# A change to a kernel

A Trainium2 kernel in raw Bass. Each change is traced through the code before it is run; then its result is given, and at the end why.

## The inputs

From the reference program:

~~~python
kernel_name = 'mk_recurrent_d1_jaxref_r8_b9789c'
_drawn_inputs = setup_inputs
def setup_inputs(seed: int=0):
    np.random.seed(seed)
    _w = jnp.asarray
    def _L0_attn_setup():
        import jax, jax.numpy as jnp
        import numpy as np
        import math
        B, T, D_IN, D_OUT = (2, 256, 512, 512)
        N_HEADS, N_KV = (32, 8)
        HEAD_DIM = D_OUT // N_HEADS
        GROUP_SIZE = N_HEADS // N_KV
        ROPE_BASE = 500000.0
        CTX = 256
        def _rope_tables(head_dim, base, seq_len):
            inv_freq = 1.0 / base ** (jnp.arange(0, head_dim, 2, dtype=jnp.float32) / head_dim)
            t = jnp.arange(seq_len, dtype=jnp.float32)
            freqs = jnp.einsum('i,j->ij', t, inv_freq)
            return (jnp.cos(freqs), jnp.sin(freqs))
        def _apply_rope(x, cos, sin):
            x1, x2 = jnp.split(x, 2, axis=-1)
            c = cos[None, None]
            s = sin[None, None]
            return jnp.concatenate([x1 * c - x2 * s, x1 * s + x2 * c], axis=-1)
        key = jax.random.key(seed)
        ks = jax.random.split(key, 5)
        scale = 0.02
        return {'x': jax.random.normal(ks[0], (B, T, D_IN), dtype=jnp.float32), 'Wq': jax.random.normal(ks[1], (D_IN, D_OUT), dtype=jnp.float32) * scale, 'Wk': jax.random.normal(ks[2], (D_IN, N_KV * HEAD_DIM), dtype=jnp.float32) * scale, 'Wv': jax.random.normal(ks[3], (D_IN, N_KV * HEAD_DIM), dtype=jnp.float32) * scale, 'Wo': jax.random.normal(ks[4], (D_OUT, D_OUT), dtype=jnp.float32) * scale}
    _L0_attn_in = _L0_attn_setup()
    def _L0_ffn_setup():
        import jax, jax.numpy as jnp
        import numpy as np
        GROUP_SIZE = 128
        THRESHOLD = 0.5
        EPS = 1e-08
        def ternary_quantize_groupwise(w):
            out_f, in_f = w.shape
            num_groups = in_f // GROUP_SIZE
            g = w.reshape(out_f, num_groups, GROUP_SIZE)
            scale = jnp.maximum(jnp.mean(jnp.abs(g), axis=-1, keepdims=True), EPS)
            w_norm = g / scale
            q = jnp.where(w_norm > THRESHOLD, 1.0, jnp.where(w_norm < -THRESHOLD, -1.0, 0.0))
            return (q * scale).reshape(out_f, in_f)
        key = jax.random.key(seed)
        k1, k2 = jax.random.split(key)
        x = jax.random.normal(k1, (2, 256, 512), dtype=jnp.float32)
        weight = jax.random.normal(k2, (512, 512), dtype=jnp.float32)
        return {'x': x, 'weight': weight}
    _L0_ffn_in = _L0_ffn_setup()
    _d = {'L0_attn_x': _L0_attn_in['x'], 'L0_attn_Wq': _L0_attn_in['Wq'], 'L0_attn_Wk': _L0_attn_in['Wk'], 'L0_attn_Wv': _L0_attn_in['Wv'], 'L0_attn_Wo': _L0_attn_in['Wo'], 'L0_ffn_weight': _L0_ffn_in['weight']}
    _x0 = _d['L0_attn_x']
    _d['L0_attn_x'] = jax.random.normal(jax.random.fold_in(jax.random.key(seed), 1), (1, 1024, 512), dtype=_x0.dtype)
    del _x0
    return _d
def setup_inputs(seed=0):
    import zlib
    import numpy as np
    out = dict(_drawn_inputs(seed))
    spreads = {}
    factors = {}
    for name, (base, spread) in spreads.items():
        noise = np.random.default_rng([zlib.crc32(name.encode()), seed]).standard_normal(out[name].shape)
        drawn = base * np.exp(spread * noise) if base else spread * noise
        out[name] = jnp.asarray(drawn.astype(out[name].dtype))
    for name, factor in factors.items():
        out[name] = (out[name] * factor).astype(out[name].dtype)
    return out
~~~

## The kernel

This version passes the check below.

~~~python
from contextlib import ExitStack
import numpy as np
import concourse.bass as bass
from concourse import mybir
F32 = mybir.dt.float32
BF16 = mybir.dt.bfloat16
ALU = mybir.AluOpType
ACT = mybir.ActivationFunctionType
AX = mybir.AxisListType
P = 128
D = 512
DC = D // P
T = 1024
NT = T // P
NH = 32
NG = 8
HG = NH // NG
HD = D // NH
HALF = HD // 2
QK = D + NG * HD
QKV = QK + NG * HD
QKH = NH + NG
NPROD = 6
KS = NPROD * HD
KM = KS + 3
QUANT = 128
NQ = D // QUANT
THRESHOLD = 0.5
SCALE_EPS = 1e-8
LN_EPS = 1e-5
SM_SCALE = 1.0 / float(np.sqrt(HD))
LOWEST = -3.0e38
ROPE_BASE = 500000.0
SPAN = 512 // P
NB = NT // SPAN
Q_SLOT = (0, 0, 0, 1, 1, 2)
K_SLOT = (0, 1, 2, 0, 1, 0)
TURN_BANKS = (0, 5)
EARLY_BANK = 0
Z_BANKS = (5, 1)
PROJ_BANKS = (1, 3)
STACK_BANKS = (6, 7)
SCORE_BANKS = (0, 1, 2)
MAX_BANKS = (3, 4, 7)
ACC_BANK = 5
SMALL_BANK = 6
MERGE_BANK = 3
OUT_BANKS = (4, 7)
PROBS = 3
PAIRS = [(b, kt) for b in range(NB) for kt in range(SPAN * (b + 1))]
def queries(b, kt):
    return min(SPAN, SPAN * (b + 1) - kt) * P
FIXED = 0.12
SCORE_TIME = [queries(*pair) / 512 + FIXED for pair in PAIRS for _ in range(HG)]
GROUP_TIME = sum(SCORE_TIME)
BLOCK_START = [sum(SCORE_TIME[:PAIRS.index((b, 0)) * HG]) for b in range(NB)]
MAX_SHARE = (1.0, 1.05, 1.0, 1.0, 1.0, 1.0, 1.0, 1.0)
ROW_LAG = (3.53, 3.53, 4.53, 4.53, 3.53, 3.53, 4.53, 3.53)
VALUE_LAG = (4, 6, 4, 4, 4, 5, 5, 4, 4, 5, 4, 4)
DRAIN_LAG = 0.05
TURN_LAG = (5.5, 4.5)
SLACK = 0.75
LEAD = GROUP_TIME - BLOCK_START[-1] + ROW_LAG[-1] + SLACK
def score_start(i):
    again, i = divmod(i, len(SCORE_TIME))
    return again * GROUP_TIME + sum(SCORE_TIME[:i])
def max_chunks(s):
    return [(half, j) for half in range(s // SPAN + 1) for j in range(HG)]
def chunks_before(s):
    return sum(len(max_chunks(r)) for r in range(s))
CHUNKS = chunks_before(NT)
def attention_steps():
    steps = []
    cost = {(s, half, j): (min(s + 1 - half * SPAN, SPAN) * P / 0.96 + 70) * MAX_SHARE[s]
            for s in range(NT) for half, j in max_chunks(s)}
    whole, at = sum(cost.values()), 0.0
    for (s, half, j), c in cost.items():
        steps.append((at / whole * GROUP_TIME - LEAD, "max", (s, half, j)))
        at += c
        if (half, j) == max_chunks(s)[-1]:
            steps.append((at / whole * GROUP_TIME - LEAD, "split", (s,)))
            steps.append((at / whole * GROUP_TIME - LEAD + ROW_LAG[s], "row", (s,)))
    for n, (b, kt) in enumerate(PAIRS):
        for j in range(HG):
            steps.append((score_start(n * HG + j), "score", (b, kt, j)))
        if kt >= SPAN * b:
            steps.append((score_start((n + 1) * HG) - 0.01, "mask", (b, kt)))
        at = score_start((n + 1) * HG + VALUE_LAG[n]) - 0.01
        steps.append((at, "value", (b, kt)))
        if kt == SPAN * (b + 1) - 1:
            steps.append((at + DRAIN_LAG, "drain", (b,)))
            steps.append((at + DRAIN_LAG + TURN_LAG[b], "turn", (b,)))
        if b == NB - 1 and kt % SPAN == SPAN - 1:
            steps.append((at + 0.02 - GROUP_TIME, "load", (kt // SPAN,)))
    return sorted(steps, key=lambda x: x[0])
STEPS = attention_steps()
def steps_within(start, stop, spans, more=()):
    found = [(time + GROUP_TIME * dg, dg, kind, args) for dg in spans for time, kind, args in STEPS
             if start <= time + GROUP_TIME * dg < stop]
    found += [(time, 0, kind, args) for time, kind, args in more if start <= time < stop]
    return [x[1:] for x in sorted(found, key=lambda x: x[0])]
def time_of(kind, s):
    return next(time for time, k, args in STEPS if k == kind and args == (s,))
FIRST_TURN = time_of("drain", 0) + 4
PARTS = [(t, 0, DC) for t in range(SPAN)] + [(t, 0, DC - 1) for t in range(SPAN, NT)]
PARTS += [(t, DC - 1, DC) for t in range(SPAN, NT)]
PART_STEP = (2.9, 0.6)
PART_LAG = 3.0
PART_START = [FIRST_TURN + 0.3 + i * PART_STEP[0] for i in range(NT)]
PART_START += [time_of("turn", 1) + 0.3 + i * PART_STEP[1] for i in range(SPAN)]
TAIL = [(FIRST_TURN, "turn", (0,))]
for _k, _at in enumerate(PART_START):
    _next = PART_START[min(_k + 1, len(PARTS) - 1)]
    TAIL += [(_at, "merge", (_k,)), (min(_next, _at + PART_LAG) + 0.05, "finish", (_k,))]
def last_part(t):
    return max(k for k, part in enumerate(PARTS) if part[0] == t)
EARLY_HALVES = ((0, 0), (1, 0), (2, 0), (3, 0), (4, 0), (4, 1), (5, 0), (5, 1), (6, 0))
WITH_PROJECTION = {5: 1, 6: 3, 7: 5}
WITH_LINEAR = {0: 0, 1: 2, 2: 4, 3: 6, 4: 7, 5: 8}
PROJECTION_SLOTS = ((), (0,), (1,), (2,), (3, 4))
LINEAR_SLOTS = ((0,), (1,), (2,), (3,), (4,))
def complete(half):
    return half[0] // SPAN == half[1]
def early_portion(n):
    s, half = EARLY_HALVES[n]
    turned = n >= 2 and complete(EARLY_HALVES[n - 2])
    slots = [[("row", (EARLY_HALVES[n - 2][0],))] if turned else []]
    slots += [[("max", (s, half, j))] for j in range(HG)]
    if complete((s, half)):
        slots[-1].append(("split", (s,)))
    return slots
EARLY = [early_portion(n) for n in range(len(EARLY_HALVES))]
EARLY_STEPS = [step for portion in EARLY for slot in portion for step in slot]
PROLOGUE = [x for x in steps_within(-GROUP_TIME, 0, (0,)) if x[1:] not in EARLY_STEPS]
FIRST_BODY = steps_within(0, GROUP_TIME, (0, 1))
BODY = steps_within(0, GROUP_TIME, (-1, 0, 1))
LAST_BODY = steps_within(0, GROUP_TIME, (-1, 0), TAIL)
del LAST_BODY[max(i for i, step in enumerate(LAST_BODY) if step == (0, "turn", (0,)))]
EPILOGUE = steps_within(GROUP_TIME, 2 * GROUP_TIME, (0,), TAIL)
def issued_before(kind, at, per_group):
    return sum(time + GROUP_TIME * dg < at for dg in (-1, 0, 1) for time, k, _ in STEPS if k == kind) - per_group
def attention(eng, steps):
    def walk(plan, g):
        for dg, kind, args in plan:
            if kind in steps:
                steps[kind](g + dg, *args)
    walk(FIRST_BODY, 0)
    with eng.Fori(1, NG - 1) as g:
        walk(BODY, g)
    walk(LAST_BODY, NG - 1)
    walk(EPILOGUE, NG - 1)
def early(steps, portion, slots=range(HG + 1)):
    if portion is not None:
        for slot in slots:
            for kind, args in EARLY[portion][slot]:
                if kind in steps:
                    steps[kind](0, *args, early=True)
def prologue(steps, linear=None):
    for i, (_, kind, args) in enumerate(PROLOGUE):
        if linear and i in (0, len(PROLOGUE) // 2):
            linear(NT - 2 + (i > 0))
        if kind in steps:
            steps[kind](0, *args)
def wait(eng, sem, value):
    if not isinstance(value, int) or value > 0:
        eng.wait_ge(sem, value)
def pass_waits(eng, sem):
    eng.sem_inc(sem, 1)
def attn_block(ap):
    return bass.AP(ap.tensor, ap.offset, [ap.ap[0], [D, SPAN], [HD, HG], [1, HD]])
def build(nc, x, wq, wk, wv, wo, weight, rope_cos, rope_sin, out):
    with ExitStack() as ctx:
        def sb(name, shape, dt=F32):
            return ctx.enter_context(nc.sbuf_tensor(name, shape, dt))
        def sem(name):
            return ctx.enter_context(nc.semaphore(name))
        x_sb = sb("x_sb", [P, NT, D])
        xn = sb("xn", [P, 2, D])
        xnT = sb("xnT", [P, DC, T])
        w_qkv = sb("w_qkv", [P, DC, QKV])
        probs = sb("probs", [P, PROBS, HG, 512])
        room = probs[:, :, :, :].rearrange("p b h n -> p (b h n)")
        sizes = (DC * D, D, D, QK, QK, QK, QK)
        starts = [sum(sizes[:i]) for i in range(len(sizes))]
        w_lin, w_pos, w_neg, rope_a, rope_b, roped, rest = [room[:, a:a + n] for a, n in zip(starts, sizes)]
        w_lin = w_lin.rearrange("p (c d) -> p c d", c=DC)
        w_linT = sb("w_linT", [P, DC, D])
        w_out = w_linT
        cos_sb = sb("cos_sb", [P, NT, HD])
        sin_sb = sb("sin_sb", [P, NT, HD])
        gate = sb("gate", [P, NT, D])
        qst = sb("qst", [KM, NH * T], BF16)
        kst = sb("kst", [KM, NG * T], BF16)
        v_all = sb("v_all", [P, NG * NT * HD])
        v_grp = sb("v_grp", [P, NT, 2 * HD])
        ident = sb("ident", [P, P])
        ident_b = sb("ident_b", [P, P], BF16)
        causal = sb("causal", [P, SPAN * P])
        stats = sb("stats", [P, NT, 6])
        mean_var = sb("mean_var", [P, NT, 2])
        var_eps = sb("var_eps", [P, NT])
        std = sb("std", [P, NT])
        rstd = sb("rstd", [P, NT])
        q_sum = sb("q_sum", [P, DC * NQ])
        q_scale = sb("q_scale", [P, DC * NQ])
        q_above = sb("q_above", [P, DC * NQ])
        q_below = sb("q_below", [P, DC * NQ])
        parts = sb("parts", [P, 2, QKH, NPROD, HD], BF16)
        seen_early = sb("seen_early", [P, 512])
        tanh_z = sb("tanh_z", [P, 2, D])
        top = sb("top", [P, 2, 2, HG])
        top_rest = sb("top_rest", [P, 2, HG])
        top_parts = sb("top_parts", [P, 2, HG, 3], BF16)
        seen = w_qkv[:, 0:3, 0:D]
        drained = w_qkv[:, 0:2, D:QKV]
        rden = sb("rden", [P, 2, SPAN, HG])
        attn = xnT[:, :, :].rearrange("p c t -> p (c t)")
        attnT = w_qkv[:, 0:2, 0:D]
        gated = w_qkv[:, 2:4, 0:D]
        bank = ctx.enter_context(nc.psum_tensor("bank", [P, 8, 512], F32))
        banks_flat = bank[:, :, :].rearrange("p b n -> p (b n)")
        x_in = [sem(f"x_in{t}") for t in range(NT)]
        wqkv_in, wout_in, wlin_in, rope_in, out_done = map(sem, ("wqkv_in", "wout_in", "wlin_in", "rope_in", "out_done"))
        zeroed, ident_ready, causal_ready, ones_ready = map(sem, ("zeroed", "ident_ready", "causal_ready", "ones_ready"))
        stats_done, mean_done, eps_done, std_done, rstd_done, xn_done = map(
            sem, ("stats_done", "mean_done", "eps_done", "std_done", "rstd_done", "xn_done"))
        quant_step, signs_done, quant_done = map(sem, ("quant_step", "signs_done", "quant_done"))
        turned, turn_copied, qkv_done = map(sem, ("turned", "turn_copied", "qkv_done"))
        rope_done, roped_done, high_done, rest_done, mid_done, low_done = map(
            sem, ("rope_done", "roped_done", "high_done", "rest_done", "mid_done", "low_done"))
        stacked, stack_out_a, stack_out_v = map(sem, ("stacked", "stack_out_a", "stack_out_v"))
        z_done, tanh_done, gate_done = map(sem, ("z_done", "tanh_done", "gate_done"))
        max_scored, max_taken, split_step, row_turned, row_placed = map(
            sem, ("max_scored", "max_taken", "split_step", "row_turned", "row_placed"))
        v_loaded, scored, exp_done, masked, valued, acc_drained, acc_turned, rden_done, divided = map(
            sem, ("v_loaded", "scored", "exp_done", "masked", "valued", "acc_drained", "acc_turned", "rden_done", "divided"))
        pool_passed, dve_passed = sem("pool_passed"), sem("dve_passed")
        merged, merge_copied, projected, gated_done, summed = map(
            sem, ("merged", "merge_copied", "projected", "gated_done", "summed"))
        def q_rows(p1, g, j, s, n=1):
            return qst[0:p1, bass.ds((g * HG + j) * T + s * P, n * P)]
        def k_rows(p1, g, kt, n=1):
            return kst[0:p1, bass.ds(g * T + kt * P, n * P)]
        def tile_no(g, s):
            return g * NT + s
        def pair_no(g, b, kt):
            return g * len(PAIRS) + PAIRS.index((b, kt))
        def chunk_no(g, s, half, j):
            return g * CHUNKS + chunks_before(s) + half * HG + j
        def heads(ap):
            return ap.rearrange("p (h d) -> p h d", d=HD)
        def z_bank(t):
            return Z_BANKS[(t + 1) % 2 if t >= DC else 0]
        def stack_src(n, b):
            flat = bank[0:KS, STACK_BANKS[n % 2], :].bitcast(BF16)
            return flat.rearrange("p (h n) -> p h n", h=8)
        def stack_dst(t, b):
            to, first = (qst, 8 * b) if b < NH // 8 else (kst, 0)
            return to[0:KS, :].rearrange("p (h t) -> p h t", t=T)[:, first:first + 8, t * P:(t + 1) * P]
        block = ctx.enter_context(nc.Block())
        @block.sync
        def _(sp):
            x_rows = x.rearrange("a (t p) d -> p (a t) d", p=P)
            for t in range(2):
                sp.dma_start(x_sb[:, t, :], x_rows[:, t, :]).then_inc(x_in[t], 16)
            sp.dma_start(w_qkv[:, :, 0:D], wq.rearrange("(c p) n -> p c n", p=P)).then_inc(wqkv_in, 16)
            for t in range(2, 4):
                sp.dma_start(x_sb[:, t, :], x_rows[:, t, :]).then_inc(x_in[t], 16)
            sp.dma_start(w_lin[:, :, :], weight.rearrange("(c p) n -> p c n", p=P)).then_inc(wlin_in, 16)
            for t in range(4, NT):
                sp.dma_start(x_sb[:, t, :], x_rows[:, t, :]).then_inc(x_in[t], 16)
            sp.wait_ge(z_done, NT)
            sp.dma_start(w_out[:, :, :], wo.rearrange("(c p) n -> p c n", p=P)).then_inc(wout_in, 16)
            out_rows = out.rearrange("a (t p) d -> p (a t) d", p=P)
            for t in range(NT):
                sp.wait_ge(summed, last_part(t) + 1)
                sp.dma_start(out_rows[:, t, :], x_sb[:, t, :]).then_inc(out_done, 16)
            sp.wait_ge(out_done, 16 * NT)
        @block.gpsimd
        def _(pool):
            pool.memset(v_grp[:, :, HD:2 * HD], 1.0).then_inc(ones_ready, 1)
            for m in (ident, ident_b, causal):
                pool.memset(m[:, :], 0.0).then_inc(zeroed, 1)
            pool.wait_ge(zeroed, 3)
            for m in (ident, ident_b):
                pool.affine_select(out=m[:, :], in_=m[:, :], compare_op=ALU.not_equal, fill=1.0, base=0,
                                   pattern=[[-1, P]], channel_multiplier=1).then_inc(ident_ready, 1)
            last_tile = causal[:, (SPAN - 1) * P:SPAN * P]
            pool.affine_select(out=last_tile, in_=last_tile, compare_op=ALU.is_ge, fill=LOWEST, base=0,
                               pattern=[[-1, P]], channel_multiplier=1).then_inc(causal_ready, 1)
            pool.wait_ge(causal_ready, 1)
            pool.memset(kst[KS:KM, :], 1.0).then_inc(ones_ready, 1)
            pool.wait_ge(ones_ready, 2)
            def quantise(c):
                pool.wait_ge(signs_done, c + 1)
                pool.tensor_tensor(w_lin[:, c, :], w_pos[:, :], w_neg[:, :], ALU.subtract).then_inc(quant_done, 1)
            def split(g, s, early=False):
                n = tile_no(g, s)
                pool.wait_ge(max_taken, chunk_no(g, s, *max_chunks(s)[-1]) + 1)
                wait(pool, row_turned, n - 1)
                pass_waits(pool, pool_passed)
                t0, t1 = top[:, s % 2, s // SPAN, :], top_rest[:, s % 2, :]
                part = [top_parts[:, s % 2, :, i] for i in range(3)]
                pool.tensor_scalar(part[0], t0, -1.0, None, ALU.mult).then_inc(split_step, 1)
                pool.wait_ge(split_step, n * 5 + 1)
                pool.tensor_tensor(t1, t0, part[0], ALU.add).then_inc(split_step, 1)
                pool.wait_ge(split_step, n * 5 + 2)
                pass_waits(pool, pool_passed)
                pool.tensor_scalar(part[1], t1, -1.0, None, ALU.mult).then_inc(split_step, 1)
                pool.wait_ge(split_step, n * 5 + 3)
                pool.tensor_tensor(t1, t1, part[1], ALU.add).then_inc(split_step, 1)
                pool.wait_ge(split_step, n * 5 + 4)
                pass_waits(pool, pool_passed)
                pool.tensor_scalar(part[2], t1, -1.0, None, ALU.mult).then_inc(split_step, 1)
            first = {"split": split}
            for t in range(NT):
                early(first, WITH_PROJECTION.get(t))
                pool.wait_ge(rope_done, t + 1)
                if t >= 1:
                    pool.wait_ge(high_done, t)
                pool.tensor_tensor(roped[:, :], rope_a[:, :], rope_b[:, :], ALU.add).then_inc(roped_done, 1)
                if t < DC:
                    quantise(t)
                early(first, WITH_LINEAR.get(t - DC))
                pool.wait_ge(mid_done, t + 1)
                stk = parts[:, t % 2]
                pool.tensor_tensor(stk[:, 0:NH, 5, :], heads(rest[:, 0:D]), stk[:, 0:NH, 3, :], ALU.subtract)
                pool.tensor_tensor(stk[:, NH:QKH, 2, :], heads(rest[:, D:QK]), stk[:, NH:QKH, 1, :],
                                   ALU.subtract).then_inc(low_done, 1)
            for t in (DC, DC + 1):
                early(first, WITH_LINEAR[t])
            def load(g, half):
                wait(pool, valued, pair_no(g - 1, NB - 1, (half + 1) * SPAN - 1) + 1)
                n = SPAN * HD
                pool.tensor_copy(v_grp[:, half * SPAN:(half + 1) * SPAN, 0:HD],
                                 heads(v_all[:, bass.ds(g * (2 * n) + half * n, n)])).then_inc(v_loaded, 1)
            def mask(g, b, kt):
                n = pair_no(g, b, kt)
                pool.wait_ge(exp_done, (n + 1) * HG)
                pass_waits(pool, pool_passed)
                at = 512 - queries(b, kt)
                p = probs[:, PAIRS.index((b, kt)) % PROBS, :, at:at + P]
                pool.affine_select(out=p, in_=p, compare_op=ALU.is_ge, fill=0.0, base=0,
                                   pattern=[[0, HG], [1, P]], channel_multiplier=-1).then_inc(masked, 1)
            steps = {"split": split, "load": load, "mask": mask}
            pool.wait_ge(rope_done, NT)
            prologue(steps)
            attention(pool, steps)
        @block.scalar
        def _(act):
            for w, lo, hi in ((wk, D, QK), (wv, QK, QKV)):
                act.dma_start(w_qkv[:, :, lo:hi], w.rearrange("(c p) n -> p c n", p=P)).then_inc(wqkv_in, 16)
            for sbuf, dram in ((cos_sb, rope_cos), (sin_sb, rope_sin)):
                act.dma_start(sbuf[:, :, :], dram).then_inc(rope_in, 16)
            def deviation(t):
                act.wait_ge(eps_done, t + 1)
                act.activation(std[:, t:t + 1], var_eps[:, t:t + 1], ACT.Sqrt).then_inc(std_done, 1)
            turn_count = 0
            def turn_out(dst):
                nonlocal turn_count
                act.wait_ge(turned, turn_count + 1)
                src = bank[:, TURN_BANKS[turn_count % 2], :].rearrange("p (c n) -> p c n", c=DC)
                act.activation(dst, src, ACT.Copy).then_inc(turn_copied, 1)
                turn_count += 1
            def x_out(t):
                turn_out(xnT[:, :, t * P:(t + 1) * P])
            def high(t):
                act.wait_ge(roped_done, t + 1)
                if t >= 2:
                    act.wait_ge(stacked, QKH // 8 * (t - 1))
                stk = parts[:, t % 2]
                q, k = heads(roped[:, 0:D]).unsqueeze(2), heads(roped[:, D:QK]).unsqueeze(2)
                act.activation(stk[:, 0:NH, 0:3, :], q.broadcast_to([P, NH, 3, HD]), ACT.Copy)
                act.activation(stk[:, NH:QKH, 0:4:3, :], k.broadcast_to([P, NG, 2, HD]), ACT.Copy)
                act.activation(stk[:, NH:QKH, 5:6, :], k, ACT.Copy).then_inc(high_done, 1)
            def stack_batch_out(t, b):
                n = t * (QKH // 8) + b
                if n % 2 == 0:
                    act.wait_ge(stacked, n + 1)
                    act.activation(stack_dst(t, b), stack_src(n, b), ACT.Copy).then_inc(stack_out_a, 1)
            def stack_out(t, portion, slots):
                for b in range(QKH // 8):
                    if b > 1 or t >= DC - 1:
                        stack_batch_out(t, b)
                    early(first, portion, slots[b])
            def z_tanh(t):
                act.wait_ge(z_done, t + 1)
                if t >= 2:
                    act.wait_ge(gate_done, t - 1)
                act.activation(tanh_z[:, t % 2, :], bank[:, z_bank(t), :], ACT.Tanh, scale=0.5).then_inc(tanh_done, 1)
            def place_rows(g, s, early=False):
                act.wait_ge(row_turned, tile_no(g, s) + 1)
                to = qst[KS:KM, bass.ds(g * (HG * T), HG * T)].rearrange("p (h t) -> p h t", h=HG)
                rows = bank[KS:KM, EARLY_BANK if early else SMALL_BANK, 0:HG * P // 2].bitcast(BF16).rearrange("p (h t) -> p h t", h=HG)
                act.activation(to[:, :, s * P:(s + 1) * P], rows, ACT.Copy).then_inc(row_placed, 1)
            first = {"row": place_rows}
            act.wait_ge(ones_ready, 1)
            act.activation(std[:, NT - 1:NT], v_grp[:, 0, HD:HD + 1], ACT.Sqrt)
            deviation(0)
            deviation(1)
            x_out(0)
            x_out(1)
            deviation(2)
            deviation(3)
            for t in range(NT):
                if t >= 2:
                    stack_out(t - 2, WITH_PROJECTION.get(t), PROJECTION_SLOTS)
                if t == 0:
                    x_out(2)
                if t <= NT - 4:
                    x_out(t + 3)
                if 1 <= t <= DC:
                    turn_out(w_linT[:, :, (t - 1) * P:t * P])
                early(first, WITH_LINEAR.get(t - DC))
                if t + 4 < NT:
                    deviation(t + 4)
                if 1 <= t < DC:
                    stack_batch_out(t - 1, 0)
                    stack_batch_out(t - 1, 1)
                high(t)
                if t >= DC:
                    z_tanh(t - DC)
            for t in (NT - 2, NT - 1):
                stack_out(t, WITH_LINEAR[t - 2], LINEAR_SLOTS)
                z_tanh(t - 2)
            def exponential(g, b, kt, j):
                n, i = pair_no(g, b, kt), PAIRS.index((b, kt))
                act.wait_ge(scored, n * HG + j + 1)
                if j == 0:
                    wait(act, valued, n + 1 - PROBS)
                w = queries(b, kt)
                act.activation(probs[:, i % PROBS, j, 512 - w:512], bank[:, SCORE_BANKS[(i * HG + j) % 3], 0:w],
                               ACT.Exp, scale=SM_SCALE).then_inc(exp_done, 1)
            def drain(g, b):
                act.wait_ge(valued, pair_no(g, b, SPAN * (b + 1) - 1) + 1)
                wait(act, acc_turned, g * NB + b)
                act.activation(drained, bank[:, ACC_BANK, :].rearrange("p (a n) -> p a n", a=2), ACT.Copy).then_inc(acc_drained, 1)
            steps = {"score": exponential, "row": place_rows, "drain": drain}
            prologue(steps, z_tanh)
            attention(act, steps)
        @block.vector
        def _(dve):
            def normalise(t):
                dve.wait_ge(x_in[t], 16)
                dve.bn_stats(stats[:, t, :], x_sb[:, t, :]).then_inc(stats_done, 1)
                dve.wait_ge(stats_done, t + 1)
                dve.bn_aggr(mean_var[:, t, :], stats[:, t, :]).then_inc(mean_done, 1)
                dve.wait_ge(mean_done, t + 1)
                dve.tensor_scalar(var_eps[:, t:t + 1], mean_var[:, t, 1:2], LN_EPS, None, ALU.add).then_inc(eps_done, 1)
                dve.wait_ge(std_done, t + 1)
                dve.reciprocal(rstd[:, t:t + 1], std[:, t:t + 1]).then_inc(rstd_done, 1)
                dve.wait_ge(rstd_done, t + 1)
                if t >= 2:
                    dve.wait_ge(turned, x_turns_before(t - 2) + 1)
                dve.tensor_scalar(xn[:, t % 2, :], x_sb[:, t, :], mean_var[:, t, 0:1], rstd[:, t:t + 1],
                                  ALU.subtract, ALU.mult).then_inc(xn_done, 1)
            def quantise(c):
                if c >= 1:
                    dve.wait_ge(quant_done, c)
                for i in range(NQ):
                    n, cols = c * NQ + i, slice(i * QUANT, (i + 1) * QUANT)
                    dve.tensor_scalar(w_pos[:, cols], w_lin[:, c, cols], q_above[:, n:n + 1], q_scale[:, n:n + 1],
                                      ALU.is_gt, ALU.mult)
                    last = dve.tensor_scalar(w_neg[:, cols], w_lin[:, c, cols], q_below[:, n:n + 1],
                                             q_scale[:, n:n + 1], ALU.is_lt, ALU.mult)
                last.then_inc(signs_done, 1)
            def maximum(g, s, half, j, early=False):
                n, c = tile_no(g, s), chunk_no(g, s, half, j)
                dve.wait_ge(max_scored, c + 1)
                if (half, j) == (0, 0):
                    wait(dve, split_step, (n - 1) * 5)
                i = (chunks_before(s) + half * HG + j) % 3
                b = EARLY_BANK if early else MAX_BANKS[i]
                tiles = s + 1 - half * SPAN
                to = top[:, s % 2, half, j:j + 1]
                if tiles > SPAN:
                    dve.tensor_reduce(to, bank[:, b, :], AX.X, ALU.max).then_inc(max_taken, 1)
                    return
                start = LOWEST
                if half:
                    dve.wait_ge(max_taken, chunk_no(g, s, 0, j) + 1)
                    start = top[:, s % 2, 0, j:j + 1]
                pass_waits(dve, dve_passed)
                w = tiles * P
                to_see = seen_early[:, 0:w] if early else seen[:, i, 0:w]
                dve.tensor_tensor_reduce(to_see, bank[:, b, 0:w], causal[:, SPAN * P - w:], 1.0, start,
                                         ALU.add, ALU.max, to).then_inc(max_taken, 1)
            for t in range(4):
                normalise(t)
            dve.wait_ge(wlin_in, 16)
            dve.tensor_reduce(q_sum[:, :], w_lin[:, :, :].rearrange("p c (n k) -> p (c n) k", k=QUANT), AX.X, ALU.add,
                              apply_absolute_value=True).then_inc(quant_step, 1)
            dve.wait_ge(quant_step, 1)
            dve.tensor_scalar(q_scale[:, :], q_sum[:, :], 1.0 / QUANT, SCALE_EPS, ALU.mult, ALU.max).then_inc(quant_step, 1)
            dve.wait_ge(quant_step, 2)
            dve.tensor_scalar(q_above[:, :], q_scale[:, :], THRESHOLD, None, ALU.mult).then_inc(quant_step, 1)
            dve.tensor_scalar(q_below[:, :], q_scale[:, :], -THRESHOLD, None, ALU.mult).then_inc(quant_step, 1)
            dve.wait_ge(quant_step, 4)
            def rotate(t):
                dve.wait_ge(qkv_done, t + 1)
                b = PROJ_BANKS[t % 2] * 512
                qk = heads(banks_flat[:, b:b + QK])
                a, r = heads(rope_a[:, :]), heads(rope_b[:, :])
                def over_heads(table, lo, hi):
                    return table[:, t, lo:hi].unsqueeze(1).broadcast_to([P, QKH, hi - lo])
                dve.tensor_tensor(a, qk, over_heads(cos_sb, 0, HD), ALU.mult)
                dve.tensor_tensor(r[:, :, 0:HALF], qk[:, :, HALF:HD], over_heads(sin_sb, 0, HALF), ALU.mult)
                dve.tensor_tensor(r[:, :, HALF:HD], qk[:, :, 0:HALF], over_heads(sin_sb, HALF, HD), ALU.mult)
                v = v_all[:, :].rearrange("p (g t d) -> p g t d", g=NG, t=NT)[:, :, t, 0:HD]
                dve.tensor_copy(v, heads(banks_flat[:, b + QK:b + QKV])).then_inc(rope_done, 1)
            def mid(t):
                dve.wait_ge(high_done, t + 1)
                if t >= 1:
                    dve.wait_ge(low_done, t)
                stk = parts[:, t % 2]
                dve.tensor_tensor(heads(rest[:, :]), heads(roped[:, :]), stk[:, :, 0, :], ALU.subtract).then_inc(rest_done, 1)
                dve.wait_ge(rest_done, t + 1)
                q, k = heads(rest[:, 0:D]).unsqueeze(2), heads(rest[:, D:QK]).unsqueeze(2)
                dve.tensor_copy(stk[:, 0:NH, 3:5, :], q.broadcast_to([P, NH, 2, HD]))
                dve.tensor_copy(stk[:, NH:QKH, 1:5:3, :], k.broadcast_to([P, NG, 2, HD])).then_inc(mid_done, 1)
            def stack_batch_out(t, b):
                n = t * (QKH // 8) + b
                if n % 2 == 1:
                    dve.wait_ge(stacked, n + 1)
                    dve.tensor_copy(stack_dst(t, b), stack_src(n, b)).then_inc(stack_out_v, 1)
            def stack_out(t, portion, slots):
                for b in range(QKH // 8):
                    if b > 1 or b == 1 and t >= DC - 1 or t == NT - 1:
                        stack_batch_out(t, b)
                    early(first, portion, slots[b])
            def gating(t):
                dve.wait_ge(tanh_done, t + 1)
                dve.scalar_tensor_tensor(gate[:, t, :], tanh_z[:, t % 2, :], 1.0, bank[:, z_bank(t), :],
                                         ALU.add, ALU.mult).then_inc(gate_done, 1)
            first = {"max": maximum}
            dve.wait_ge(causal_ready, 1)
            dve.wait_ge(rope_in, 32)
            for t in range(NT):
                if t >= 2:
                    stack_out(t - 2, WITH_PROJECTION.get(t), PROJECTION_SLOTS)
                rotate(t)
                if t + 4 < NT:
                    normalise(t + 4)
                if 1 <= t < DC:
                    stack_batch_out(t - 1, 0)
                    stack_batch_out(t - 1, 1)
                if t < DC:
                    quantise(t)
                else:
                    early(first, WITH_LINEAR[t - DC], range(HG))
                    stack_batch_out(t - 1, 0)
                    early(first, WITH_LINEAR[t - DC], (HG,))
                mid(t)
                if t >= DC:
                    gating(t - DC)
            for t in (NT - 2, NT - 1):
                stack_out(t, WITH_LINEAR[t - 2], LINEAR_SLOTS)
                gating(t - 2)
            def divide(g, b):
                n = g * NB + b
                dve.wait_ge(acc_turned, n + 1)
                res = bank[:, SMALL_BANK, :].rearrange("p (t h d) -> p t h d", t=SPAN, h=HG)
                r = rden[:, b, :, :]
                dve.reciprocal(r, res[:, :, :, HD]).then_inc(rden_done, 1)
                dve.wait_ge(rden_done, n + 1)
                to = attn[:, bass.ds(g * (HG * HD) + b * (SPAN * D), (SPAN - 1) * D + HG * HD)]
                to = attn_block(to)
                dve.tensor_tensor(to, res[:, :, :, 0:HD], r.unsqueeze(3).broadcast_to([P, SPAN, HG, HD]),
                                  ALU.mult).then_inc(divided, 1)
            def merge(_, k):
                dve.wait_ge(merged, k + 1)
                if k >= 2:
                    dve.wait_ge(projected, k - 1)
                n = (PARTS[k][2] - PARTS[k][1]) * P
                dve.tensor_copy(attnT[:, k % 2, 0:n], bank[:, MERGE_BANK, 0:n]).then_inc(merge_copied, 1)
            def finish(_, k):
                t, first_chunk, _ = PARTS[k]
                dve.wait_ge(projected, k + 1)
                dve.scalar_tensor_tensor(gated[:, k % 2, :], bank[:, OUT_BANKS[k % 2], :], 0.5, gate[:, t, :],
                                         ALU.mult, ALU.mult).then_inc(gated_done, 1)
                dve.wait_ge(gated_done, k + 1)
                if first_chunk:
                    dve.wait_ge(summed, PARTS.index((t, 0, first_chunk)) + 1)
                dve.tensor_tensor(x_sb[:, t, :], gated[:, k % 2, :], x_sb[:, t, :], ALU.add).then_inc(summed, 1)
            steps = {"max": maximum, "turn": divide, "merge": merge, "finish": finish}
            prologue(steps, gating)
            attention(dve, steps)
        @block.tensor
        def _(pe):
            turn_count = 0
            def turn(src):
                nonlocal turn_count
                wait(pe, turn_copied, turn_count - 1)
                for c in range(DC):
                    last = pe.transpose(bank[:, TURN_BANKS[turn_count % 2], c * P:(c + 1) * P],
                                        src[:, c * P:(c + 1) * P], ident[:, :])
                last.then_inc(turned, 1)
                turn_count += 1
            def x_turn(t):
                pe.wait_ge(xn_done, t + 1)
                turn(xn[:, t % 2, :])
            def project(t, stacks=None):
                pe.wait_ge(turn_copied, x_turns_before(t) + 1)
                if t >= 2:
                    pe.wait_ge(rope_done, t - 1)
                b, portion = PROJ_BANKS[t % 2], WITH_PROJECTION.get(t)
                for lo, hi, dst in ((0, D, b), (D, QKV, b + 1)):
                    for c in range(DC):
                        if stacks is not None and (lo == 0 or c == 0):
                            stack(stacks, c + DC * (lo > 0))
                        last = pe.matmul(bank[:, dst, 0:hi - lo], xnT[:, c, t * P:(t + 1) * P], w_qkv[:, c, lo:hi],
                                         start=(c == 0), stop=(c == DC - 1))
                        if (lo, c) == (D, DC - 1):
                            last.then_inc(qkv_done, 1)
                        if (lo, c) == (0, 0):
                            early(first, WITH_LINEAR.get(t - 1 - DC), (DC,))
                        if lo == 0 and c > 0:
                            early(first, portion, (c - 1,))
                        if lo > 0 and c % 2 == 1:
                            early(first, portion, (DC - 1 + c // 2,))
            def linear(t, stacks=None):
                if t == 0:
                    pe.wait_ge(turn_copied, turn_count)
                if t == DC:
                    pe.wait_ge(rope_done, NT - 1)
                else:
                    wait(pe, gate_done, t if t < DC else t - 1)
                portion = WITH_LINEAR.get(t)
                for c in range(DC):
                    if stacks is not None:
                        stack(stacks, c)
                    last = pe.matmul(bank[:, z_bank(t), :], xnT[:, c, t * P:(t + 1) * P], w_linT[:, c, :],
                                     start=(c == 0), stop=(c == DC - 1))
                    if c == DC - 1:
                        last.then_inc(z_done, 1)
                    if stacks is not None and c == 0:
                        early(first, WITH_LINEAR[t - 1], (DC,))
                    early(first, portion, (c,))
                if stacks is not None:
                    stack(stacks, DC)
            def stack(t, b):
                if b == 0:
                    pe.wait_ge(low_done, t + 1)
                    pe.wait_ge(mid_done, t + 1)
                    pe.wait_ge(high_done, t + 1)
                n = t * (QKH // 8) + b
                wait(pe, stack_out_v if n % 2 else stack_out_a, n // 2)
                dst = bank[0:KS, STACK_BANKS[n % 2], :].bitcast(BF16)
                for i in range(8):
                    last = pe.transpose(dst[:, i * P:(i + 1) * P],
                                        parts[:, t % 2, 8 * b + i].rearrange("p n d -> p (n d)"), ident_b[:, :])
                last.then_inc(stacked, 1)
            chunks_out = rows_out = 0
            def stacks_needed(s):
                n = (s + 1) * (QKH // 8)
                pe.wait_ge(stack_out_a, (n + 1) // 2)
                pe.wait_ge(stack_out_v, n // 2)
            def early_bank_free(chunks):
                pe.wait_ge(turn_copied, TURNS)
                wait(pe, max_taken, chunks)
                wait(pe, row_placed, rows_out)
            def score_for_max(g, s, half, j, early=False):
                nonlocal chunks_out
                c = chunks_before(s) + half * HG + j
                b = EARLY_BANK if early else MAX_BANKS[c % 3]
                if early:
                    stacks_needed(s)
                    early_bank_free(c)
                    chunks_out = c + 1
                else:
                    wait(pe, max_taken, chunk_no(g, s, half, j) - 2)
                n = min(s + 1 - half * SPAN, SPAN)
                pe.matmul(bank[:, b, 0:n * P], q_rows(KS, g, j, s), k_rows(KS, g, half * SPAN, n),
                          start=True, stop=True).then_inc(max_scored, 1)
            def small_bank_free(g, kind, s):
                at = time_of(kind, s)
                rows = g * NT + issued_before("row", at, NT)
                wait(pe, row_placed, min(rows, NG * NT) if isinstance(g, int) else rows)
                wait(pe, divided, g * NB + issued_before("turn", at, NB))
            def turn_rows(g, s, early=False):
                nonlocal rows_out
                n = tile_no(g, s)
                pe.wait_ge(split_step, (n + 1) * 5)
                if early:
                    early_bank_free(chunks_out)
                    rows_out = s + 1
                else:
                    small_bank_free(g, "row", s)
                dst = bank[KS:KM, EARLY_BANK if early else SMALL_BANK, 0:HG * P // 2].bitcast(BF16)
                for j in range(HG):
                    last = pe.transpose(dst[:, j * P:(j + 1) * P], top_parts[:, s % 2, j, :], ident_b[:, :])
                last.then_inc(row_turned, 1)
            first = {"max": score_for_max, "row": turn_rows}
            pe.wait_ge(ident_ready, 2)
            x_turn(0)
            x_turn(1)
            pe.wait_ge(wqkv_in, 48)
            for t in range(NT):
                project(t, t - 2 if t >= 2 else None)
                if t == 0:
                    x_turn(2)
                if t <= NT - 4:
                    x_turn(t + 3)
                if 1 <= t <= DC:
                    pe.wait_ge(quant_done, t)
                    turn(w_lin[:, t - 1, :])
                if t >= DC:
                    linear(t - DC)
            linear(NT - DC, NT - 2)
            linear(NT - DC + 1, NT - 1)
            early(first, WITH_LINEAR[DC + 1], (DC,))
            def score(g, b, kt, j):
                n, i = pair_no(g, b, kt), PAIRS.index((b, kt)) * HG + j
                if kt == 0 and j == 0:
                    pe.wait_ge(row_placed, tile_no(g, SPAN * (b + 1)))
                wait(pe, exp_done, n * HG + j - 2)
                w = queries(b, kt)
                pe.matmul(bank[:, SCORE_BANKS[i % 3], 0:w], k_rows(KM, g, kt),
                          q_rows(KM, g, j, SPAN * (b + 1) - w // P, w // P),
                          start=True, stop=True).then_inc(scored, 1)
            def value(g, b, kt):
                n, i = pair_no(g, b, kt), PAIRS.index((b, kt))
                if kt == 0:
                    wait(pe, acc_drained, g * NB + b)
                if b == kt // SPAN and kt % SPAN == 0:
                    pe.wait_ge(v_loaded, NB * g + b + 1)
                pe.wait_ge(exp_done, (n + 1) * HG)
                if kt >= SPAN * b:
                    pe.wait_ge(masked, g * NT + kt + 1)
                w = queries(b, kt)
                for j in range(HG):
                    last = pe.matmul(bank[j * 2 * HD:(j + 1) * 2 * HD, ACC_BANK, 512 - w:512], v_grp[:, kt, :],
                                     probs[:, i % PROBS, j, 512 - w:512], start=(kt == 0),
                                     stop=(kt == SPAN * (b + 1) - 1))
                last.then_inc(valued, 1)
            def turn_back(g, b):
                pe.wait_ge(acc_drained, g * NB + b + 1)
                small_bank_free(g, "turn", b)
                for i in range(SPAN):
                    last = pe.transpose(bank[:, SMALL_BANK, i * P:(i + 1) * P], drained[:, i // 2, i % 2 * P:(i % 2 + 1) * P],
                                        ident[:, :])
                last.then_inc(acc_turned, 1)
            def merge(_, k):
                t, lo, hi = PARTS[k]
                pe.wait_ge(divided, NG // DC * hi * NB - (hi == DC and t < SPAN))
                pe.wait_ge(max_taken, NG * CHUNKS)
                wait(pe, merge_copied, k)
                for i, c in enumerate(range(lo, hi)):
                    last = pe.transpose(bank[:, MERGE_BANK, i * P:(i + 1) * P],
                                        attn[:, t * D + c * P:t * D + (c + 1) * P], ident[:, :])
                last.then_inc(merged, 1)
            def finish(_, k):
                _, lo, hi = PARTS[k]
                if k == 0:
                    pe.wait_ge(wout_in, 16)
                pe.wait_ge(merge_copied, k + 1)
                wait(pe, gated_done, k - 1)
                for i, c in enumerate(range(lo, hi)):
                    last = pe.matmul(bank[:, OUT_BANKS[k % 2], :], attnT[:, k % 2, i * P:(i + 1) * P], w_out[:, c, :],
                                     start=(c == lo), stop=(c == hi - 1))
                last.then_inc(projected, 1)
            steps = {"max": score_for_max, "row": turn_rows, "score": score, "value": value, "turn": turn_back,
                     "merge": merge, "finish": finish}
            pe.wait_ge(stack_out_a, NT * (QKH // 8) // 2)
            pe.wait_ge(stack_out_v, NT * (QKH // 8) // 2)
            pe.wait_ge(ones_ready, 2)
            prologue(steps, linear)
            pe.wait_ge(gate_done, NT)
            attention(pe, steps)
TURNS = NT + DC
def x_turns_before(t):
    return t + max(0, t - 4)
def rope_tables():
    inv = (1.0 / ROPE_BASE ** (np.arange(0, HD, 2, dtype=np.float32) / np.float32(HD))).astype(np.float32)
    freqs = np.arange(T, dtype=np.float32)[:, None] * inv[None, :]
    cos, sin = np.cos(freqs).astype(np.float32), np.sin(freqs).astype(np.float32)
    def by_tile(a):
        return np.ascontiguousarray(a.reshape(NT, P, HD).transpose(1, 0, 2))
    return by_tile(np.concatenate([cos, cos], 1)), by_tile(np.concatenate([-sin, sin], 1))
_INS = ["L0_attn_x", "L0_attn_Wq", "L0_attn_Wk", "L0_attn_Wv", "L0_attn_Wo", "L0_ffn_weight"]
def kernel(**inputs):
    import concourse.bacc as bacc
    from concourse.bass_utils import run_bass_kernel_spmd
    nc = bacc.Bacc("TRN2", target_bir_lowering=False, num_devices=1)
    arrays = {name: np.ascontiguousarray(inputs[name]) for name in _INS}
    arrays["rope_cos"], arrays["rope_sin"] = rope_tables()
    args = [nc.dram_tensor(name, a.shape, mybir.dt.from_np(a.dtype), kind="ExternalInput").ap()
            for name, a in arrays.items()]
    out = nc.dram_tensor("out", (1, T, D), F32, kind="ExternalOutput").ap()
    build(nc, *args, out)
    got = run_bass_kernel_spmd(nc, [arrays], core_ids=[0])
    return got.results[0]["out"]
~~~

## The check

Each version is built for the chip and then run in the instruction-level simulator with its race detector on. The run must end, and the outputs must be finite and agree with the reference within bounds. A version can fail by a data race, a semaphore race, a deadlock, NaN or inf, wrong values, a read of memory that it has not written, or a refusal by the build. The simulator fills memory that was never written with NaN and refuses most reads of bytes that still belong to an earlier tile.

## Change 1, to the kernel above

~~~diff
--- before.py
+++ after.py
@@ -59,7 +59,7 @@
 VALUE_LAG = (4, 6, 4, 4, 4, 5, 5, 4, 4, 5, 4, 4)
 DRAIN_LAG = 0.05
 TURN_LAG = (5.5, 4.5)
-SLACK = 0.75
+SLACK = 1.75
 LEAD = GROUP_TIME - BLOCK_START[-1] + ROW_LAG[-1] + SLACK
 def score_start(i):
     again, i = divmod(i, len(SCORE_TIME))
@@ -92,7 +92,15 @@
             steps.append((at + DRAIN_LAG + TURN_LAG[b], "turn", (b,)))
         if b == NB - 1 and kt % SPAN == SPAN - 1:
             steps.append((at + 0.02 - GROUP_TIME, "load", (kt // SPAN,)))
-    return sorted(steps, key=lambda x: x[0])
+    return beside_values(sorted(steps, key=lambda x: x[0]))
+def beside_values(steps):
+    rounds = [at + GROUP_TIME * dg for dg in (-3, -2, -1, 0, 1) for at, kind, _ in steps if kind == "value"]
+    def moved(at, kind, args):
+        if kind == "row":
+            at = min(rounds, key=lambda r: abs(r - ROW_SHIFT - at)) - 0.001 * (NT - args[0])
+        return at, kind, args
+    return sorted((moved(*step) for step in steps), key=lambda x: x[0])
+ROW_SHIFT = 0.5
 STEPS = attention_steps()
 def steps_within(start, stop, spans, more=()):
     found = [(time + GROUP_TIME * dg, dg, kind, args) for dg in spans for time, kind, args in STEPS
~~~

### Trace

1. The diff, in order.
 - `SLACK` 0.75 → 1.75: `LEAD` grows by 1, so every max, split and row step is issued one unit earlier.
 - `attention_steps` now returns `beside_values(...)`, which moves each "row" step to just before the "value" step nearest to its own time plus `ROW_SHIFT` and re-sorts. This touches `row_turned`, `row_placed`, `split_step`, PSUM bank 6 and `top_parts`.
 - `ROW_SHIFT = 0.5` is new. It is assigned before `STEPS = attention_steps()` calls its reader, so the name resolves.

2. Numbers. Block 0 takes 4·(1.12+0.87+0.62+0.37)=11.92 and block 1 takes 29.84, so GROUP_TIME=41.76. LEAD=41.76−11.92+3.53+1.75=35.12. Split times for s0..s7: −33.62, −31.01, −27.54, −23.09, −17.13, −10.19, −2.27, 6.64. Value times modulo a group: 4.47, 7.95, 11.17, 11.91, 16.39, 20.87, 26.47, 30.95, 34.31, 37.79, 40.64, 41.75.

3. Rows before moving: −30.09, −27.48, −23.01, −18.56, −13.60, −6.66, 2.26, 10.17. After: −29.858, −25.377, −20.896, −15.295, −15.294, −7.453, 4.468, 11.169. Rows 3 and 4 share a round, but the `0.001 * (NT - args[0])` term keeps 3 before 4. The previous group's row 7 lands at −30.591, before row 0. `row_turned` and `row_placed` therefore still count tiles in order.

4. Could a row come before its split? Every row is later than its own split: row 4 −15.294 against −17.13, row 5 −7.453 against −10.19, row 7 11.169 against 6.64. The PE's `split_step (n + 1) * 5` is fed by an earlier pool step.

5. Could a score need a row that stands later on PE? Block 0 at time 0 waits for `row_placed` 8g+4, and row 3 is at −15.295. Block 1 at 11.92 waits for 8g+8, and row 7 is at 11.169. Both rows precede their reader on PE and on ACT.

6. Split s waits for `row_turned >= n - 1`, which is row s−2. In body time, s0 (8.14) needs row 6 (4.468). s2 (14.22) needs row 0 (11.902), s3 (18.67) row 1 (16.383), s4 (24.63) row 2 (20.864), s5 (31.57) row 3 (26.465). s1 is different: its split stands at 10.75 and needs the previous row 7 at 11.169, a later slot.

7. Is step 6's inversion a cycle? Pool halts at 10.75 until PE reaches 11.169. In between PE has block-0 scores, which need exponentials, and the first max matmul of s2. That one needs DVE's max s1 up to its second chunk, whose first chunk waits for `(n - 1) * 5`, the split of the previous s7 at 6.64, already issued. Row 7 needs split s7 (6.64), row 6 placed, and the previous group's block-1 divide at 9.02. The value at 7.95 needs the mask at 4.47. Exponentials for pair 3 need only `valued` for pair 0. None needs a pool step after 10.75, so pool merely stalls.

8. Bank 6 counts. `issued_before` recomputes from the new `STEPS`. Turns are at 21.94 and 50.78. Row 0 counts 8−8=0 rows and 0−2 turns, giving `divided` 2g−2. Row 6 gets 2g−1 and row 7 gets 2g. Turn 0 counts 8+8+3−8=11 rows; turn 1 counts 15. At g=6 in the loop, turn 0 asks for 59; the last group is capped at 64 by `min`. Each writer thus waits for every earlier reader of bank 6.

9. Buffers. DVE overwrites `top[:, s % 2]` only after split s−2; `top_parts` is rewritten only after row s−2. Both guards are counts unaffected by the timetable. Max s3 at 14.22 waits for split s1, which row 7 at 11.169 releases.

10. Prologue. Early rows are 0..4, all at negative times, so none repeats in `FIRST_BODY`. What remains is row 5, load 0, four max chunks of (6,1), split 6, and three chunks of s7 at −2.27, −1.15, −0.04: ten entries, up from nine. `linear(7)`, `z_tanh(7)` and `gating(7)` all move to index 5 together, before the same step. Linear 7 needs six gates, all earlier on DVE. Row 5 needs five placed rows, all early.

11. Tail. Row 7 precedes `FIRST_TURN` = 20.44, and the deleted duplicate turn is still the last one. Merge keeps its `max_taken` wait. Rows added between PE matmuls leave `scored`, `exp_done` and `valued` counts alone.

12. Forecast: a pass. The riskiest new order is pool's split s1 standing ahead of row 7; it closes because nothing that PE needs up to row 7 is a pool step after 10.75.

Verdict before the run: it passes the check (chance of passing: 91 in 100).

### Result

The version passed the check. It also gave the right result on a Trainium2 chip.

## Why change 1 passed

A near version failed with a data race:

~~~text
PsumBankConflict: PSUM bank conflict (core 0): PE WRITE(bank) and the earlier Activation READ(bank) both use PSUM bank 6, partitions 96-127, and nothing orders them: the earlier instruction is Activation instruction #119 and engine PE is only synchronized with Activation instructions through #115.
Prior Instruction I-995 : ACT Activation wait:S[row_turned]>=12 out=[dt.bfloat16@qst_set+3150208:[[32768, 3], [1024, 4], [1, 128]]] in=[dt.bfloat16@bank_set+792576:[[8192, 3], [1, 512]], 0, 1, 0] func=ActivationFunctionType.Copy  update:S[row_placed]++1
[cut]
~~~

From that version to this one:

~~~diff
--- before.py
+++ after.py
@@ -98,5 +98,5 @@
     def moved(at, kind, args):
         if kind == "row":
-            at = min(rounds, key=lambda r: abs(r - ROW_SHIFT - at)) - 0.001
+            at = min(rounds, key=lambda r: abs(r - ROW_SHIFT - at)) - 0.001 * (NT - args[0])
         return at, kind, args
     return sorted((moved(*step) for step in steps), key=lambda x: x[0])
~~~

The weakest place is the bank 6 guard between rows 3 and 4. Moving rows beside values sends both to the round at −15.29. `small_bank_free` turns the timetable into a semaphore value through `issued_before`, whose test is a strict `time + GROUP_TIME * dg < at`.

With the term `- 0.001 * (NT - args[0])`, row 3 sits at −15.295 and row 4 at −15.294. Row 4 then counts 8+4−8=4 rows and waits for `row_placed` 8g+4.

The near version subtracts a constant 0.001. The times tie, and the stable sort still issues row 3 first, but row 4 no longer counts it and asks for only 8g+3.

The message fits: ACT waits for `row_turned>=12`, which is g=1, s=3, and reads partitions from `KS`=96 in bank 6. The PE write is likely row 4 of that group, released at `row_placed` 11 instead of 12. Group 0 is spared because its row 4 takes the early path through `early_bank_free`.

The deciding rule, that a count guarding a bank must include every step issued earlier that uses that bank and quadrant and that nothing else orders, comes from the code. The need to keep two engines off one bank and quadrant is in the message and in the Trainium skill's PSUM page.

The trace in hindsight. The forecast was right, but the closing is incomplete. Step 3 found that rows 3 and 4 share a round and credited the `NT - args[0]` term only with their order, which a stable sort would keep anyway. Step 8 came nearest to deciding the case: it recomputed the counts for rows 0, 6, 7 and both turns, yet not row 4's `row_placed` count of 8g+4, the one the term protects. Its general sentence, "Each writer thus waits for every earlier reader of bank 6", holds here and fails in the near version. Step 12 named pool's split s1 as the riskiest order instead. The pass settles in the simulator the stall of steps 6 and 7 (10.75 against 11.169) and the ten prologue entries of step 10.

To carry over. When a schedule change gives two steps the same time and wait values are counted with a strict comparison of times, recompute the wait of the later of the tied steps. A correct issue order does not show that its count includes the earlier one.
